# A change to a kernel

A Trainium2 kernel in raw Bass. Each change is traced through the code before it is run; then its result is given, and at the end why.

## The inputs

From the reference program:

~~~python
kernel_name = 'mk_xattn_ffn_d2_seqx_r8_758b27'
~~~

The reference program's inputs, by name, type and shape:

~~~text
x: float32 [32, 64, 512]
ctx_4096: float32 [32, 64, 512]
L0_ffn_lora_A: float32 [8, 16, 512]
L0_ffn_lora_B: float32 [8, 512, 16]
L0_ffn_W: float32 [512, 512]
L0_ffn_bias: float32 [512]
L0_ffn_lora_weights: float32 [8]
L1_xattn_Wq: float32 [512, 512]
L1_xattn_bq: float32 [512]
L1_xattn_Wk: float32 [512, 128]
L1_xattn_bk: float32 [128]
L1_xattn_Wv: float32 [512, 128]
L1_xattn_bv: float32 [128]
L1_xattn_Wo: float32 [512, 512]
L1_xattn_bo: float32 [512]
L1_ffn_gate_w: float32 [512, 8]
L1_ffn_up_w: float32 [512, 1024]
L1_ffn_down_w: float32 [1024, 512]
L1_ffn_fc1_w: float32 [512, 256]
L1_ffn_fc2_w: float32 [256, 512]
L1_ffn_expert_w: float32 [256, 256]
L1_ffn_ln_gamma: float32 [512]
L1_ffn_ln_beta: float32 [512]
~~~

## The kernel

This version passes the check below. Parts that the changes do not touch are left out, as marked.

~~~python
from contextlib import ExitStack
import concourse.bass as bass
import numpy as np
from concourse import mybir
ALU = mybir.AluOpType
ACT = mybir.ActivationFunctionType
AX = mybir.AxisListType
F32 = mybir.dt.float32
F32R = mybir.dt.float32r
BF16 = mybir.dt.bfloat16
P = 128
BATCHES, SEQ, D = 32, 64, 512
TOKENS = BATCHES * SEQ
NT = TOKENS // P
DC = D // P
TOP = 8
ADAPT, RANK = 8, 16
LORA_SCALE = 32 / RANK
NKV, GROUPS, HD = 8, 4, 16
KVW = NKV * HD
PAIRS = NKV // 2
PART = NKV // 2
INNER, LAT, EXPERTS = 1024, 256, 8
IC = INNER // P
EPS = 1e-5
PIECE = 1024
WARM = 5
HALF = D // 2
# ... lines 29 to 33 left out
SMALL = SEL0 + PAIRS * P
STACK = 2 * HD
GUARD = 3 * STACK
def transform(n, inputs, swapped):
    h = n // 2
    m = np.zeros((inputs, n))
    s = np.arange(inputs)
    for f in range(h + 1):
        m[:, f] = np.cos(2 * np.pi * ((f * s) % n) / n)
    for f in range(1, h):
        m[:, h + f] = -np.sin(2 * np.pi * ((f * s) % n) / n)
    return np.roll(m, h, axis=1) if swapped else m
# ... lines 46 to 59 left out
def constants():
# ... lines 61 to 64 left out
        rows = slice(SEQ * b, SEQ * b + SEQ)
# ... lines 66 to 74 left out
    small[:, HEAD0:HEAD0 + PART] = np.tile(np.repeat(np.eye(PART), HD, axis=0), (2, 1))
# ... lines 76 to 79 left out
    small[:, PAIR0:PAIR0 + 2] = np.tile(np.repeat(np.eye(2), HD, axis=0), (PAIRS, 1))
    small[:, HALF0], small[:, EPS0], small[:, MINUS0] = -0.5, EPS, -1.0
    return dft.astype(np.float32), small.astype(np.float32)
def wait(eng, sem, value):
    if not (isinstance(value, int) and value <= 0):
        eng.wait_ge(sem, value)
def build(nc, x, ctx_in, ctx_tr, lora_a, lora_bt, w0_t, b0, lora_w, wq, bq, wk, bk, wv, bv, wo, bo,
# ... lines 87 to 90 left out
    out_rows = out.rearrange("b s d -> (b s) d")
    x2_rows = nc.dram_tensor("x2_rows", [TOKENS, D], F32, kind="Internal").ap()
    with ExitStack() as ctx:
        def sb(name, shape, dt=F32, stack=ctx):
            return stack.enter_context(nc.sbuf_tensor(name, shape, dt))
        def sem(name):
            return ctx.enter_context(nc.semaphore(name))
        ps_a = ctx.enter_context(nc.psum_tensor("ps_a", [P, 1024], F32))
        ps_b = ctx.enter_context(nc.psum_tensor("ps_b", [P, 1024], F32))
        singles = [ctx.enter_context(nc.psum_tensor(f"bank{i}", [P, 512], F32)) for i in (4, 5)]
        wide = ctx.enter_context(nc.psum_tensor("wide", [P, 1024], F32))
        bank = [ps_a[:, 0:512], ps_a[:, 512:1024], ps_b[:, 0:512], ps_b[:, 512:1024],
                singles[0][:], singles[1][:], wide[:, 0:512], wide[:, 512:1024]]
        small = sb("small", [P, SEL0 - FIRST])
        ident = small[:, IDENT0 - FIRST:IDENT0 - FIRST + P]
# ... lines 106 to 112 left out
        gamma_all = sb("gamma_all", [P, D])
# ... lines 114 to 164 left out
        down_h, down_l = sb("down_h", [P, IC * D], F32R), sb("down_l", [P, IC * D], F32R)
# ... lines 166 to 170 left out
        q_stack = sb("q_stack", [P, PAIRS, D], F32R)
        kbd_b = sb("kbd_b", [P, 2, PART * SEQ], BF16)
        gmax = sb("gmax", [P, 2, 2, 2, PART])
        probs = sb("probs", [P, 2, PAIRS, GROUPS * SEQ])
# ... lines 175 to 181 left out
        x2_res, x3, x3b, x3c, xn4 = (sb(n, [P, D]) for n in ("x2_res", "x3", "x3b", "x3c", "xn4"))
        t4_h, t4_l = sb("t4_h", [P, D], F32R), sb("t4_l", [P, D], F32R)
        lg, rw = sb("lg", [P, TOP]), sb("rw", [P, 1])
        stage2 = sb("stage2", [P, INNER + 2 * D])
        act2, routed, z = stage2[:, 0:INNER], stage2[:, INNER:INNER + D], stage2[:, INNER + D:]
        ht_h, ht_l = sb("ht_h", [P, D], F32R), sb("ht_l", [P, D], F32R)
        bn4, mv4, va4, rs4 = (sb(n, [P, w]) for n, w in (("bn4", 6), ("mv4", 2), ("va4", 1), ("rs4", 1)))
        bn5, mv5, va5, rs5 = (sb(n, [P, w]) for n, w in (("bn5", 6), ("mv5", 2), ("va5", 1), ("rs5", 1)))
        SEMS = """stage2_in stage2_hi stage2_lo vbd_zero
# ... lines 191 to 204 left out
        S = {name: sem(name) for name in SEMS}
        x2_stored = (S["x2_stored"], S["x2_odd_stored"])
        block = ctx.enter_context(nc.Block())
        def cols(w, c, n):
            return w[:, c * n:(c + 1) * n]
        def rows(dram, t):
            return dram[bass.ts(t, P), :]
        LEAD = 3
        def pass1_loop(body, peeled=lambda i: None):
            for i in range(-LEAD, NT + 2):
                body(i)
                peeled(i)
        LORA_BANK, MERGE_BANK = (6, 7, 5, 6), (4, 3, 4, 3)
        def live(t):
            return not isinstance(t, int) or 0 <= t < NT
        LEAD2 = 4
        EARLY = NT - 2
        def early(i, later=0):
            return isinstance(i, int) and i == EARLY + later
        def turned_bank(t):
            return bank[4 if isinstance(t, int) and t == 0 else 5]
        def opening(i):
            return isinstance(i, int) and i == 1 - LEAD2
        def down_staged(i):
            return isinstance(i, int) and i < 3 - LEAD2
        def capped(n, t):
            return n * (min(max(t, 0), NT) if isinstance(t, int) else t)
        def pass2_loop(eng, body, peeled=lambda i: None):
            for i in range(1 - LEAD2, 2):
                body(i)
                peeled(i)
            with eng.Fori(2, NT - LEAD2) as i:
                body(i)
            for i in range(NT - LEAD2, NT + 1):
                body(i)
# ... lines 240 to 246 left out
        PIECES = []
# ... lines 248 to 254 left out
        FIRST_UP = 5
        stage_in = (S["stage_in"], S["stage_odd_in"])
        LANDED = [16 * sum(len(PIECES[m][0]) for m in range(n % 2, n + 1, 2)) for n in range(len(PIECES))]
        def piece_of(i):
            return i - 1 if 0 <= i - 1 < len(PIECES) else None
        @block.sync
        def _(sp):
# ... lines 262 to 270 left out
            def load2(t):
                if live(t):
                    if isinstance(t, int) and t < 2:
                        sp.wait_ge(x2_stored[t], 16)
                        sp.wait_ge(S["xn1_s"], NT)
                        sp.wait_ge(S["v_ps"], NT)
                    wait(sp, S["qx_ps"], t)
                    sp.dma_start(xn3[:], rows(x2_rows, t)).then_inc(S["tile_loaded"], 16)
                    wait(sp, S["ct_lo"], t)
                    sp.dma_start(ctx2[:], rows(turned_rows, t)).then_inc(S["ctx2_loaded"], 16)
# ... lines 281 to 309 left out
            def peeled(i):
                if i == -3:
                    sp.dma_start(gate_raw[:], gate_w.rearrange("(c p) n -> p c n", p=P)).then_inc(S["gate_in"], 16)
                    for tile, dram in ((b0_all[:], b0), (bq_all[:], bq), (bkv_all[:, 0:KVW], bk),
                                       (bkv_all[:, KVW:2 * KVW], bv), (bo_all[:], bo), (gamma_all[:], gamma),
                                       (beta_all[:], beta)):
                        sp.dma_start(tile, dram.rearrange("(a n) -> a n", a=1).to_broadcast([P, tile.shape[1]])
                                     ).then_inc(S["bcast_in"], 16)
            pass1_loop(body, peeled)
            def body2(i):
                if not isinstance(i, int) or i + 4 >= 2:
                    load2(i + 4)
                t = i + 2
                if live(t):
                    wait(sp, S["x3_s"], t)
                    if isinstance(t, int) and t == 0:
                        sp.wait_ge(S["sel_s"], 3)
                    sp.dma_start(x2_res[:], rows(x2_rows, t)).then_inc(S["res2_loaded"], 16)
                t = i - 1
                if live(t):
                    sp.wait_ge(S["o_s"], t + 1)
                    sp.dma_start(rows(out_rows, t), z[:]).then_inc(S["out_stored"], 16)
            def peeled2(i):
                if i == 1 - LEAD2:
                    for stored in x2_stored:
                        sp.wait_ge(stored, 8 * NT)
                    sp.wait_ge(S["stage_lo"], len(PIECES))
                    sp.dma_start(x2_res[GUARD:, :], small_in[GUARD:, SEL0:SMALL]).then_inc(S["sel_in"], 16)
                if down_staged(i):
                    c = i + LEAD2 - 1
                    wait(sp, S["stage2_lo"], c)
                    sp.dma_start(stage2[:].rearrange("p (c n) -> p c n", c=DC), down_v[:, DC * c:DC * (c + 1), :]
                                 ).then_inc(S["stage2_in"], 16)
            pass2_loop(sp, body2, peeled2)
            sp.wait_ge(S["out_stored"], 16 * NT)
        @block.scalar
        def _(act):
            def stack(out, halves, parts):
                for part in parts:
                    for p in range(PAIRS):
                        last = act.activation(out[STACK * part:STACK * (part + 1), p, :],
                                              halves[STACK * p:STACK * (p + 1), :].bitcast(F32), ACT.Copy)
                return last
            def context_high(t):
                if live(t):
                    act.wait_ge(S["ctx2_loaded"], 16 * (t + 1))
                    wait(act, S["kv_ps"], t)
                    act.activation(ct_h[:], ctx2[:], ACT.Copy).then_inc(S["ct_hi"], 1)
            def query_high(t):
                if live(t):
                    act.wait_ge(S["qx_ps"], t + 1)
                    wait(act, S["qy_ps"], t)
                    act.activation(xt_h[:], turned_bank(t), ACT.Copy).then_inc(S["qx_hi"], 1)
            def body(i):
# ... lines 364 to 423 left out
                if live(t):
                    act.wait_ge(S["ffn_ps"], t + 1)
                    wait(act, x2_stored[t % 2], 16 * (t // 2))
                    act.activation(x2s[t % 2][:], bank[7], ACT.Copy).then_inc(S["x2_raw"], 1)
                if early(i):
                    query_high(0)
            def peeled(i):
                if i == -1:
                    act.wait_ge(S["gate_in"], 16)
                    act.activation(rt_h[:, :, D:], gate_raw[:], ACT.Copy).then_inc(S["gate_split"], 1)
            pass1_loop(body, peeled)
            for c in range(2):
                act.wait_ge(S["ef_ps"], c + 1)
                act.activation(ex_fc2[:, c, :], bank[(3, 1)[c]], ACT.Copy).then_inc(S["ef_ready"], 1)
            act.wait_ge(S["x2_s"], NT)
            def body2(i):
                t = i + 1
                if live(t):
                    act.wait_ge(S["t4_ps"], t + 1)
                    wait(act, S["rt_out_ps"], 2 * t)
                    act.activation(t4_h[:], bank[4], ACT.Copy).then_inc(S["t4_hi"], 1)
                t = i + 3
                if live(t):
                    act.wait_ge(S["qkt_ps"], t + 1)
                    wait(act, S["kbd_s"], 3 * t)
                    act.activation(kt_h[:], bank[1][:, 0:P], ACT.Copy).then_inc(S["kt_hi"], 1)
                    wait(act, S["qt_lo"], t)
                    act.activation(qt_h[:], bank[0], ACT.Copy).then_inc(S["qt_hi"], 1)
                    wait(act, S["g_ps"], 2 * t)
                    act.activation(qt_b[:].rearrange("p b g q -> p g b q"),
                                   bank[0].rearrange("p (g b q) -> p g b q", g=GROUPS, b=2), ACT.Copy
                                   ).then_inc(S["qt_bs"], 1)
                t = i
                if live(t):
                    act.wait_ge(S["ht_ps"], 2 * t + 1)
                    wait(act, S["dn_ps"], 2 * t)
                    act.activation(ht_h[:], bank[5], ACT.Copy).then_inc(S["ht_hi"], 1)
                    wait(act, S["o_s"], t)
                    act.wait_ge(S["x3b_s"], t + 1)
                    act.activation(x3c[:], x3b[:], ACT.Copy).then_inc(S["x3c_s"], 1)
                context_high(i + 4)
                t = i + 3
                if live(t):
                    if isinstance(t, int) and t == 0:
                        for stored in x2_stored:
                            act.wait_ge(stored, 8 * NT)
                    wait(act, S["kbd_s"], 3 * t)
                    act.wait_ge(S["kt_hi"], t + 1)
# ... lines 472 to 478 left out
                if live(t):
                    act.wait_ge(S["y_s"], 2 * t + 2)
                    wait(act, S["wo_ps"], t)
                    act.activation(y_h[:], y_flat, ACT.Copy).then_inc(S["y_hi"], 1)
                t = i + 3
                if live(t):
                    stack(q_stack, qt_h, (1,))
                    act.wait_ge(S["qt_lo"], t + 1)
                    stack(q_stack, qt_l, (2,)).then_inc(S["qs_s"], 1)
                t = i + 1
                if live(t):
                    if isinstance(t, int) and t == 0:
                        act.wait_ge(S["stage2_lo"], 2)
                    wait(act, S["ht_ps"], 2 * t)
                    for c in range(2):
                        act.wait_ge(S["u_ps"], 2 * t + c + 1)
                        act.activation(act2[:, c * D:(c + 1) * D], bank[6 + c], ACT.Relu).then_inc(S["relu_s"], 1)
                t = i
                if live(t):
                    act.wait_ge(S["ht_ps"], 2 * t + 2)
                    act.wait_ge(S["dn_ps"], 2 * t + 1)
                    act.activation(ht_h[:], bank[5], ACT.Copy).then_inc(S["ht_hi"], 1)
                query_high(i + 4)
                t = i + 3
                if live(t):
# ... lines 504 to 510 left out
                    act.wait_ge(S["s_ps"], 2 * t + 1)
                    wait(act, S["pv_ps"], 2 * t)
                    act.activation(probs[:, 0].rearrange("p a b -> p (a b)"), wide[:], ACT.Exp, scale=HD ** -0.5
                                   ).then_inc(S["probs_s"], 1)
                if down_staged(i):
                    c = i + LEAD2 - 1
                    act.wait_ge(S["stage2_in"], 16 * (c + 1))
                    act.activation(down_h[:, DC * D * c:DC * D * (c + 1)], stage2[:], ACT.Copy).then_inc(S["stage2_hi"], 1)
                t = i + 1
                if live(t):
                    act.wait_ge(S["rt_out_ps"], 2 * t + 2)
                    wait(act, S["kv_s"], capped(1, t + 4))
                    act.wait_ge(S["rw_s"], t + 1)
                    wait(act, S["z_s"], t)
                    act.activation(routed[:, HALF:], bank[4][:, 0:HALF], ACT.Copy, scale=rw[:])
                    act.activation(routed[:, 0:HALF], bank[2][:, HALF:], ACT.Copy, scale=rw[:]).then_inc(S["routed_s"], 1)
                t = i + 3
                if live(t):
                    act.wait_ge(S["s_ps"], 2 * t + 2)
# ... lines 530 to 533 left out
        def _(pool):
            def rstd(t, mv, var, rs, n):
                pool.wait_ge(S[f"mv{n}_s"], t + 1)
                pool.tensor_tensor(var[:], mv[:, 1:2], eps, ALU.add).then_inc(S[f"va{n}_s"], 1)
                pool.wait_ge(S[f"va{n}_s"], t + 1)
                pool.tensor_tensor(rs[:], var[:], half, ALU.pow).then_inc(S[f"rs{n}_s"], 1)
            def normaliser(t, mv, var, rs, nm, nb, n):
                rstd(t, mv, var, rs, n)
                pool.tensor_tensor(nm[:], mv[:, 0:1], minus, ALU.mult).then_inc(S[f"nm{n}_s"], 1)
                pool.wait_ge(S[f"rs{n}_s"], t + 1)
                pool.wait_ge(S[f"nm{n}_s"], t + 1)
                pool.tensor_tensor(nb[:], nm[:], rs[:], ALU.mult).then_inc(S[f"nb{n}_s"], 1)
            pool.wait_ge(S["const_in"], 16)
            def body(i):
# ... lines 548 to 586 left out
                if live(t):
                    x2_t = x2s[t % 2]
                    pool.wait_ge(S["x2_raw"], t + 1)
                    pool.tensor_tensor(x2_t[:], x2_t[:], x1[t % 3][:], ALU.add).then_inc(S["x2_res"], 1)
                    pool.wait_ge(S["x2_res"], t + 1)
                    pool.tensor_tensor(x2_t[:], x2_t[:], b0_all[:], ALU.add).then_inc(S["x2_s"], 1)
            pass1_loop(body)
            pool.wait_ge(S["x2_s"], NT)
            heads = head_of.unsqueeze(2).to_broadcast([P, PART, SEQ])
            def body2(i):
                t = i - 1
                if live(t):
                    pool.wait_ge(S["zn_s"], t + 1)
                    pool.tensor_tensor(z[:], z[:], gamma_all[:], ALU.mult).then_inc(S["zg_s"], 1)
                    pool.wait_ge(S["zg_s"], t + 1)
                    pool.wait_ge(S["x3c_s"], t + 1)
                    pool.tensor_tensor(z[:], z[:], x3c[:], ALU.add).then_inc(S["o_s"], 1)
                t = i + 3
                if live(t):
                    def spread(out, kt, b):
                        k = kt[:, SEQ * b:SEQ * (b + 1)].bitcast(F32).unsqueeze(1).to_broadcast([P, PART, SEQ])
                        pool.tensor_tensor(out[:, b, :].rearrange("p (h k) -> p h k", h=PART), k, heads, ALU.mult
                                           ).then_inc(S["kbd_s"], 1)
                    pool.wait_ge(S["kt_hi"], t + 1)
                    wait(pool, S["g_ps"], 2 * t)
                    spread(kbd_b, kt_h, 0)
                    spread(kbd_b, kt_h, 1)
                t = i + 2
                if live(t):
                    pool.wait_ge(S["y_hi"], t + 1)
                    wait(pool, S["wo_ps"], t)
                    pool.tensor_tensor(y_l[:], y_flat, y_h[:].bitcast(F32),
                                       ALU.subtract).then_inc(S["y_lo"], 1)
                    pool.wait_ge(S["res2_loaded"], 16 * (t + 1))
                    pool.tensor_tensor(x2_res[:], x2_res[:], bo_all[:], ALU.add).then_inc(S["x2b_s"], 1)
                t = i + 4
                if live(t):
                    rstd(t, mv3, va3, rs3, 3)
                t = i + 1
                if live(t):
                    pool.wait_ge(S["x3_s"], t + 1)
                    wait(pool, S["x3c_s"], t)
                    pool.tensor_tensor(x3b[:], x3[:], beta_all[:], ALU.add).then_inc(S["x3b_s"], 1)
                t = i + 3
                if live(t):
                    pool.wait_ge(S["kp_s"], t + 1)
                    wait(pool, S["s_ps"], 2 * t)
                    pool.tensor_tensor(k_stack[0:GUARD].rearrange("r p b (h k) -> r (p b) h k", h=2),
                                       k_pairs.rearrange("r p (b k) -> r (p b) k", b=2).unsqueeze(2)
                                       .to_broadcast([GUARD, 2 * PAIRS, 2, SEQ]),
                                       head_of_pair[0:GUARD].unsqueeze(1).unsqueeze(3)
                                       .to_broadcast([GUARD, 2 * PAIRS, 2, SEQ]), ALU.mult).then_inc(S["kbd_s"], 1)
                t = i + 2
                if live(t):
                    rstd(t, mv4, va4, rs4, 4)
                t = i + 1
                if live(t):
                    pool.wait_ge(S["relu_s"], 2 * t + 2)
                    pool.tensor_tensor(act2[:], act2[:], act2[:], ALU.mult).then_inc(S["h_s"], 1)
                t = i
                if live(t):
                    rstd(t, mv5, va5, rs5, 5)
            pass2_loop(pool, body2)
        def wait_alone(eng, sem, value, done, times):
            value = value if isinstance(value, int) else eng.snap(eng.to_reg(value))
            eng.wait_ge(done, times)
            wait(eng, sem, value)
        @block.vector
        def _(dve):
            dve.memset(blank[:], 0.0).then_inc(S["blank_s"], 1)
            def context_low(t):
                if live(t):
                    dve.wait_ge(S["ct_hi"], t + 1)
                    wait(dve, S["kv_ps"], t)
                    dve.tensor_tensor(ct_l[:], ctx2[:], ct_h[:].bitcast(F32), ALU.subtract
                                      ).then_inc(S["ct_lo"], 1)
                    dve.wait_ge(S["tile_loaded"], 16 * (t + 1))
                    dve.bn_stats(bn3[:], xn3[:]).then_inc(S["bn3_s"], 1)
                    wait_alone(dve, S["bn3_s"], t + 1, S["x_loaded"], 16)
                    dve.bn_aggr(mv3[:], bn3[:]).then_inc(S["mv3_s"], 1)
            def normalised(t):
                if live(t):
                    dve.wait_ge(S["rs3_s"], t + 1)
                    dve.tensor_scalar(xn3[:], xn3[:], mv3[:, 0:1], rs3[:], ALU.subtract, ALU.mult
                                      ).then_inc(S["xn3_s"], 1)
            def keys_values(t):
                if live(t):
                    dve.wait_ge(S["kv_ps"], t + 1)
                    wait(dve, S["qkt_ps"], t)
                    wait(dve, S["vbd_s"], t)
                    dve.tensor_tensor(kv_sb[:], bank[2][:, 0:2 * KVW], bkv_all[:], ALU.add).then_inc(S["kv_s"], 1)
                    dve.wait_ge(S["qx_hi"], t + 1)
                    wait(dve, S["qy_ps"], t)
                    dve.tensor_tensor(xt_l[:], turned_bank(t), xt_h[:].bitcast(F32), ALU.subtract
                                      ).then_inc(S["qx_lo"], 1)
            def queries(t):
                if live(t):
                    dve.wait_ge(S["qy_ps"], t + 1)
                    wait(dve, S["qkt_ps"], t)
                    dve.tensor_tensor(q_sb[:].rearrange("p (g h d) -> p h g d", g=GROUPS, h=NKV),
                                      bank[0].rearrange("p (h g d) -> p h g d", g=GROUPS, h=NKV),
                                      bq_all[:].rearrange("p (h g d) -> p h g d", g=GROUPS, h=NKV), ALU.add
                                      ).then_inc(S["q_s"], 1)
# ... lines 690 to 756 left out
            def peeled(i):
                if i == -2:
                    dve.wait_ge(S["w0_in"], 16)
                    for c in range(DC):
                        dve.wait_ge(S["w0_ps"], c + 1)
                        dve.tensor_tensor(w0_sum[:, c, :], bank[LORA_BANK[c]], w0_sum[:, c, :], ALU.add
                                          ).then_inc(S["w0_add"], 1)
                if i == -1:
                    dve.wait_ge(S["gate_split"], 1)
                    dve.tensor_tensor(rt_l[:, :, D:], gate_raw[:], rt_h[:, :, D:].bitcast(F32), ALU.subtract
                                      ).then_inc(S["gate_split"], 1)
# ... lines 768 to 772 left out
            def merged(c):
                dve.wait_ge(S["rt_ps"], c + 1)
                dve.tensor_copy(rt_h[:, c, 0:D], bank[MERGE_BANK[c]]).then_inc(S["rt_hi"], 1)
                dve.wait_ge(S["rt_hi"], c + 1)
                dve.tensor_tensor(rt_l[:, c, 0:D], bank[MERGE_BANK[c]], rt_h[:, c, 0:D].bitcast(F32), ALU.subtract
                                  ).then_inc(S["rt_lo"], 1)
            merged(0)
            def maxima(t, b):
                dve.wait_ge(S["g_ps"], 2 * t + b + 1)
                for r in range(2):
                    dve.tensor_reduce(gmax[:, b, :, r, :],
                                      bank[r].rearrange("p (n h k) -> p n h k", n=2, h=PART), AX.X, ALU.max
                                      ).then_inc(S["gmax_s"], 1)
            def body2(i):
                t = i + 1
                if live(t):
                    dve.wait_ge(S["t4_hi"], t + 1)
                    wait(dve, S["rt_out_ps"], 2 * t)
                    dve.tensor_tensor(t4_l[:], bank[4], t4_h[:].bitcast(F32), ALU.subtract).then_inc(S["t4_lo"], 1)
                t = i + 3
                if live(t):
                    dve.wait_ge(S["kt_hi"], t + 1)
                    wait(dve, S["kbd_s"], 3 * t)
                    dve.tensor_tensor(kt_l[:], bank[1][:, 0:P], kt_h[:].bitcast(F32), ALU.subtract).then_inc(S["kt_lo"], 1)
                    dve.wait_ge(S["qt_bs"], t + 1)
                    wait(dve, S["qs_s"], t)
                    dve.tensor_tensor(qt_l[:], bank[0], qt_h[:].bitcast(F32), ALU.subtract).then_inc(S["qt_lo"], 1)
                t = i
                if live(t):
                    dve.wait_ge(S["ht_hi"], 2 * t + 1)
                    wait(dve, S["dn_ps"], 2 * t)
                    dve.tensor_tensor(ht_l[:], bank[5], ht_h[:].bitcast(F32), ALU.subtract).then_inc(S["ht_lo"], 1)
                t = i + 2
                if live(t):
                    wait(dve, S["wo_ps"], t)
                    for b in range(2):
                        part = bank[2 + b].rearrange("p (n g q) -> p n g q", n=2, g=GROUPS)
                        dve.wait_ge(S["pv_ps"], 2 * t + b + 1)
                        dve.reciprocal(y[:, :, b, :], part[:, 1]).then_inc(S["den_s"], 1)
                        dve.wait_ge(S["den_s"], 2 * t + b + 1)
                        dve.tensor_tensor(y[:, :, b, :], part[:, 0], y[:, :, b, :], ALU.mult).then_inc(S["y_s"], 1)
                t = i + 1
                if live(t):
                    wait_alone(dve, S["rt_out_ps"], 2 * t + 1, S["x_loaded"], 16)
                    dve.max(lg[:], bank[4][:, HALF:HALF + EXPERTS]).then_inc(S["top_s"], 1)
                    dve.wait_ge(S["top_s"], t + 1)
                    wait(dve, S["routed_s"], t)
                    dve.tensor_tensor(rw[:], lg[:, 0:1], lg[:, 1:2], ALU.add).then_inc(S["rw_s"], 1)
                t = i + 3
# ... lines 822 to 829 left out
                if live(t):
                    dve.wait_ge(S["wo_ps"], t + 1)
                    dve.wait_ge(S["x2b_s"], t + 1)
                    wait(dve, S["x3b_s"], t)
                    dve.tensor_tensor(x3[:], bank[2], x2_res[:], ALU.add).then_inc(S["x3_s"], 1)
                    dve.wait_ge(S["x3_s"], t + 1)
                    dve.bn_stats(bn4[:], x3[:]).then_inc(S["bn4_s"], 1)
                    wait_alone(dve, S["bn4_s"], t + 1, S["x_loaded"], 16)
                    dve.bn_aggr(mv4[:], bn4[:]).then_inc(S["mv4_s"], 1)
                t = i + 3
                if live(t):
                    maxima(t, 1)
                t = i
                if live(t):
                    dve.wait_ge(S["ht_hi"], 2 * t + 2)
                    dve.wait_ge(S["dn_ps"], 2 * t + 1)
                    dve.tensor_tensor(ht_l[:], bank[5], ht_h[:].bitcast(F32), ALU.subtract).then_inc(S["ht_lo"], 1)
                t = i + 2
                if live(t):
                    dve.wait_ge(S["rs4_s"], t + 1)
# ... lines 850 to 853 left out
                if live(t):
                    wait(dve, S["pv_ps"], 2 * t)
                    dve.wait_ge(S["kv_s"], t + 1)
                    for b in range(2):
# ... lines 858 to 861 left out
                    if isinstance(t, int) and t == 0:
# ... lines 863 to 866 left out
                        zeros = zero_col[GUARD:, :].unsqueeze(2).to_broadcast([P - GUARD, PAIRS, D])
                        dve.tensor_tensor(q_stack[GUARD:], zeros, zeros, ALU.mult).then_inc(S["sel_s"], 1)
                keys_values(i + 4)
                if opening(i):
# ... lines 871 to 873 left out
                if live(t):
                    dve.wait_ge(S["dn_ps"], 2 * t + 2)
                    dve.wait_ge(S["routed_s"], t + 1)
                    wait(dve, S["out_stored"], 16 * t)
                    dve.tensor_tensor(z[:], bank[3], routed[:], ALU.add).then_inc(S["z_s"], 1)
                    dve.wait_ge(S["z_s"], t + 1)
                    dve.bn_stats(bn5[:], z[:]).then_inc(S["bn5_s"], 1)
                    wait_alone(dve, S["bn5_s"], t + 1, S["x_loaded"], 16)
                    dve.bn_aggr(mv5[:], bn5[:]).then_inc(S["mv5_s"], 1)
                queries(i + 4)
                if down_staged(i):
# ... lines 885 to 887 left out
                    dve.tensor_tensor(down_l[:, part], stage2[:], down_h[:, part].bitcast(F32), ALU.subtract
                                      ).then_inc(S["stage2_lo"], 1)
                t = i
                if live(t):
                    dve.wait_ge(S["rs5_s"], t + 1)
                    dve.tensor_scalar(z[:], z[:], mv5[:, 0:1], rs5[:], ALU.subtract, ALU.mult).then_inc(S["zn_s"], 1)
            pass2_loop(dve, body2)
        @block.tensor
        def _(pe):
            def split_product(out_ps, w_hi, w_lo, m_hi, m_lo, start, stop):
                pe.matmul(out_ps, w_hi, m_hi, start=start, stop=False)
                pe.matmul(out_ps, w_hi, m_lo, start=False, stop=False)
                return pe.matmul(out_ps, w_lo, m_hi, start=False, stop=stop)
# ... lines 901 to 919 left out
            def queries(t):
                if live(t):
                    pe.wait_ge(S["qx_lo"], t + 1)
                    wait(pe, S["gmax_s"], 4 * t)
                    for c in range(DC):
                        last = split_product(bank[0], cols(xt_h, c, P), cols(xt_l, c, P),
                                             cols(wq_h, c, D), cols(wq_l, c, D), c == 0, c == DC - 1)
                    last.then_inc(S["qy_ps"], 1)
            def transform(out_ps, col, src):
                for b in range(2):
                    k = slice(SEQ * b, SEQ * (b + 1))
                    last = pe.matmul(out_ps[:, D * b:D * (b + 1)], dft[k, col:col + P], src[k, :], start=True, stop=True)
                return last
# ... lines 933 to 1000 left out
            def peeled(i):
                if i == -2:
                    pe.wait_ge(S["bt_ready"], 1)
                    for c in range(DC):
                        if c == 3:
                            pe.wait_ge(S["w0_add"], 1)
                        pe.matmul(bank[LORA_BANK[c]], cols(a_raw, c, P), b_t[:], start=True, stop=True
                                  ).then_inc(S["w0_ps"], 1)
# ... lines 1009 to 1016 left out
            def merge(c):
                for k in range(2):
                    last = pe.matmul(bank[MERGE_BANK[c]], fc1_t[:, k, P * c:P * (c + 1)], ex_fc2[:, k, :],
                                     start=(k == 0), stop=(k == 1))
                last.then_inc(S["rt_ps"], 1)
            pe.wait_ge(S["ef_ready"], 2)
            pe.wait_ge(S["qx_lo"], 1)
            merge(0)
            pe.wait_ge(S["x2_s"], NT)
            pe.wait_ge(S["stage_lo"], len(PIECES))
            def routed_part(t, lo, hi, out_ps):
                for c in range(DC):
                    last = split_product(out_ps[:, 0:hi - lo], cols(t4_h, c, P), cols(t4_l, c, P),
                                         rt_h[:, c, lo:hi], rt_l[:, c, lo:hi], c == 0, c == DC - 1)
                last.then_inc(S["rt_out_ps"], 1)
            def spin(n):
                for _ in range(n):
                    pe.matmul(bank[6], cols(wq_h, 0, P), cols(wq_h, 0, D), start=True, stop=True)
            def turn(i):
                return i if isinstance(i, int) else None
            def body2(i):
                t = i + 1
                if live(t):
                    pe.wait_ge(S["xn4_s"], t + 1)
                    wait(pe, S["routed_s"], t)
                    for c in range(DC):
                        last = pe.transpose(cols(bank[4], c, P), cols(xn4, c, P), ident)
                    last.then_inc(S["t4_ps"], 1)
                t = i + 3
                if live(t):
# ... lines 1047 to 1049 left out
                    for g in range(GROUPS):
                        pe.transpose(cols(bank[0], g, P), cols(q_sb, g, P), ident)
                    pe.transpose(bank[1][:, 0:P], kv_sb[:, 0:KVW], ident).then_inc(S["qkt_ps"], 1)
                t = i
                if live(t):
                    pe.wait_ge(S["h_s"], t + 1)
                    wait(pe, S["qx_lo"], capped(1, t + 4))
                    for c in range(DC):
                        last = pe.transpose(cols(bank[5], c, P), cols(act2, c, P), ident)
                    last.then_inc(S["ht_ps"], 1)
                t = i + 2
                if live(t):
                    pe.wait_ge(S["vbd_s"], t + 1)
                    wait(pe, S["kv_s"], capped(1, t + 2))
                    wait(pe, S["z_s"], t - 2)
                    if isinstance(t, int) and t == 0:
                        pe.wait_ge(S["rt_lo"], DC)
                    for b in range(2):
                        pe.wait_ge(S["probs_s"], 2 * t + b + 1)
                        for n in range(2):
                            for p in range(PAIRS):
                                lhs = ones_bd if n else vbd[:, b, p].rearrange("k h d -> k (h d)")
                                last = pe.matmul(bank[2 + b][32 * p:32 * (p + 1), 256 * n:256 * (n + 1)], lhs,
                                                 probs[:, b, p, :], start=True, stop=True)
                        last.then_inc(S["pv_ps"], 1)
                t = i + 1
                if live(t):
# ... lines 1077 to 1085 left out
                def rough_scores(b):
                    for n in range(2):
                        for r in range(2):
                            k = slice(SEQ * r, SEQ * (r + 1))
                            last = pe.matmul(bank[r][:, HALF * n:HALF * (n + 1)],
                                             qt_b[k, b, 2 * n:2 * n + 2, :].rearrange("p g q -> p (g q)"), kbd_b[k, b, :],
                                             start=True, stop=True)
                    last.then_inc(S["g_ps"], 1)
                def down(t, part):
                    for c in range(DC):
                        last = split_product(bank[3], cols(ht_h, c, P), cols(ht_l, c, P),
                                             cols(down_h, DC * part + c, D), cols(down_l, DC * part + c, D),
                                             part == 0 and c == 0, part == 1 and c == DC - 1)
                    last.then_inc(S["dn_ps"], 1)
                t = i + 3
                if live(t):
                    pe.wait_ge(S["kbd_s"], 3 * t + 2)
# ... lines 1103 to 1106 left out
                if opening(i):
                    merge(1)
                t = i
                if live(t):
                    if isinstance(t, int) and t == 0:
                        pe.wait_ge(S["stage2_lo"], 2)
                    if turn(t) == NT - 1:
                        spin(12)
                    pe.wait_ge(S["ht_lo"], 2 * t + 1)
                    wait(pe, S["y_s"], capped(2, t + 3))
                    down(t, 0)
                t = i + 2
# ... lines 1119 to 1124 left out
                                             cols(wo_h, g, D), cols(wo_l, g, D), g == 0, g == GROUPS - 1)
                    last.then_inc(S["wo_ps"], 1)
                t = i
                if live(t):
                    for c in range(DC):
                        last = pe.transpose(cols(bank[5], c, P), cols(act2, DC + c, P), ident)
                    last.then_inc(S["ht_ps"], 1)
                t = i + 3
                if live(t):
                    pe.wait_ge(S["gmax_s"], 4 * t + 2)
                    rough_scores(1)
                t = i + 1
                if live(t):
                    wait(pe, S["x3_s"], capped(1, t + 2))
                    routed_part(t, 0, HALF, bank[2][:, HALF:])
                keys_values(i + 4)
# ... lines 1141 to 1150 left out
                    for c in (2, 3):
                        pe.wait_ge(S["rt_lo"], c - 1)
                        merge(c)
                t = i
                if live(t):
                    pe.wait_ge(S["ht_lo"], 2 * t + 2)
                    down(t, 1)
                def scores(t, b):
                    for p in range(PAIRS):
                        last = pe.matmul(wide[:, 256 * p:256 * (p + 1)], k_stack[:, p, b, :],
                                         q_stack[:, p, :].rearrange("r (g b q) -> r g b q", g=GROUPS, b=2)[:, :, b, :],
                                         start=True, stop=True)
                    last.then_inc(S["s_ps"], 1)
# ... lines 1164 to 1166 left out
                if live(t):
# ... lines 1168 to 1170 left out
                    pe.wait_ge(S["ngm_s"], t + 1)
                    wait(pe, S["relu_s"], 2 * (t - 1))
                    scores(t, 0)
                queries(i + 4)
# ... lines 1175 to 1179 left out
_INS = ["x", "ctx_4096", "ctx_turned", "L0_ffn_lora_A", "L0_ffn_lora_B", "L0_ffn_W", "L0_ffn_bias", "L0_ffn_lora_weights",
# ... lines 1181 to 1183 left out
def kernel(**inputs):
# ... lines 1185 to 1201 left out
    for name, a in named:
        arrays[f"in_{name}"] = a
        args.append(nc.dram_tensor(f"in_{name}", a.shape, _mybir.dt.from_np(a.dtype), kind="ExternalInput").ap())
    out = nc.dram_tensor("out", (BATCHES, SEQ, D), _mybir.dt.float32, kind="ExternalOutput").ap()
# ... lines 1206 to 1208 left out
~~~

## The check

Each version is built for the chip and then run in the instruction-level simulator with its race detector on. The run must end, and the outputs must be finite and agree with the reference within bounds. A version can fail by a data race, a semaphore race, a deadlock, NaN or inf, wrong values, a read of memory that it has not written, or a refusal by the build. The simulator fills memory that was never written with NaN and refuses most reads of bytes that still belong to an earlier tile.

## Change 1, to the kernel above

~~~diff
--- before.py
+++ after.py
@@ -221,6 +221,22 @@
         EARLY = NT - 2
         def early(i, later=0):
             return isinstance(i, int) and i == EARLY + later
+        def final(t):
+            return isinstance(t, int) and t == NT - 1
+        def closing(i):
+            return isinstance(i, int) and i == NT - 2
+        def act_of(t):
+            return probs[:, 0].rearrange("p a b -> p (a b)") if final(t) else act2
+        def routed_of(t):
+            return probs[:, 1, 0:2].rearrange("p a b -> p (a b)") if isinstance(t, int) and t == NT - 2 else routed
+        def z_of(t):
+            return probs[:, 1, 2:4].rearrange("p a b -> p (a b)") if final(t) else z
+        def ht_of(t, part):
+            return (q_stack[:, 2 * part, :], q_stack[:, 2 * part + 1, :]) if final(t) else (ht_h[:], ht_l[:])
+        def ht_bank(t, part):
+            return bank[part if final(t) else 5]
+        def down_bank(t):
+            return bank[6 if final(t) else 3]
         def turned_bank(t):
             return bank[4 if isinstance(t, int) and t == 0 else 5]
         def opening(i):
@@ -328,7 +344,7 @@
                 t = i - 1
                 if live(t):
                     sp.wait_ge(S["o_s"], t + 1)
-                    sp.dma_start(rows(out_rows, t), z[:]).then_inc(S["out_stored"], 16)
+                    sp.dma_start(rows(out_rows, t), z_of(t)).then_inc(S["out_stored"], 16)
             def peeled2(i):
                 if i == 1 - LEAD2:
                     for stored in x2_stored:
@@ -436,6 +452,11 @@
                 act.wait_ge(S["ef_ps"], c + 1)
                 act.activation(ex_fc2[:, c, :], bank[(3, 1)[c]], ACT.Copy).then_inc(S["ef_ready"], 1)
             act.wait_ge(S["x2_s"], NT)
+            def hidden_high(t, part):
+                act.wait_ge(S["ht_ps"], 2 * t + part + 1)
+                if not final(t):
+                    wait(act, S["dn_ps"], 2 * t + part)
+                act.activation(ht_of(t, part)[0], ht_bank(t, part), ACT.Copy).then_inc(S["ht_hi"], 1)
             def body2(i):
                 t = i + 1
                 if live(t):
@@ -454,10 +475,9 @@
                                    bank[0].rearrange("p (g b q) -> p g b q", g=GROUPS, b=2), ACT.Copy
                                    ).then_inc(S["qt_bs"], 1)
                 t = i
-                if live(t):
-                    act.wait_ge(S["ht_ps"], 2 * t + 1)
-                    wait(act, S["dn_ps"], 2 * t)
-                    act.activation(ht_h[:], bank[5], ACT.Copy).then_inc(S["ht_hi"], 1)
+                if live(t) and not final(t):
+                    hidden_high(t, 0)
+                if live(t):
                     wait(act, S["o_s"], t)
                     act.wait_ge(S["x3b_s"], t + 1)
                     act.activation(x3c[:], x3b[:], ACT.Copy).then_inc(S["x3c_s"], 1)
@@ -489,15 +509,15 @@
                 if live(t):
                     if isinstance(t, int) and t == 0:
                         act.wait_ge(S["stage2_lo"], 2)
-                    wait(act, S["ht_ps"], 2 * t)
+                    wait(act, *((S["pv_ps"], 2 * NT) if final(t) else (S["ht_ps"], 2 * t)))
                     for c in range(2):
                         act.wait_ge(S["u_ps"], 2 * t + c + 1)
-                        act.activation(act2[:, c * D:(c + 1) * D], bank[6 + c], ACT.Relu).then_inc(S["relu_s"], 1)
-                t = i
-                if live(t):
-                    act.wait_ge(S["ht_ps"], 2 * t + 2)
-                    act.wait_ge(S["dn_ps"], 2 * t + 1)
-                    act.activation(ht_h[:], bank[5], ACT.Copy).then_inc(S["ht_hi"], 1)
+                        act.activation(act_of(t)[:, c * D:(c + 1) * D], bank[6 + c], ACT.Relu).then_inc(S["relu_s"], 1)
+                t = i
+                if live(t) and not final(t):
+                    hidden_high(t, 1)
+                if closing(i):
+                    hidden_high(NT - 1, 0)
                 query_high(i + 4)
                 t = i + 3
                 if live(t):
@@ -521,9 +541,13 @@
                     act.wait_ge(S["rt_out_ps"], 2 * t + 2)
                     wait(act, S["kv_s"], capped(1, t + 4))
                     act.wait_ge(S["rw_s"], t + 1)
-                    wait(act, S["z_s"], t)
-                    act.activation(routed[:, HALF:], bank[4][:, 0:HALF], ACT.Copy, scale=rw[:])
-                    act.activation(routed[:, 0:HALF], bank[2][:, HALF:], ACT.Copy, scale=rw[:]).then_inc(S["routed_s"], 1)
+                    wait(act, *((S["pv_ps"], 2 * NT) if isinstance(t, int) and t == NT - 2 else
+                                (S["z_s"], t - 1 if final(t) else t)))
+                    act.activation(routed_of(t)[:, HALF:], bank[4][:, 0:HALF], ACT.Copy, scale=rw[:])
+                    act.activation(routed_of(t)[:, 0:HALF], bank[2][:, HALF:], ACT.Copy, scale=rw[:]
+                                   ).then_inc(S["routed_s"], 1)
+                if closing(i):
+                    hidden_high(NT - 1, 1)
                 t = i + 3
                 if live(t):
                     act.wait_ge(S["s_ps"], 2 * t + 2)
@@ -595,7 +619,7 @@
             heads = head_of.unsqueeze(2).to_broadcast([P, PART, SEQ])
             def body2(i):
                 t = i - 1
-                if live(t):
+                if live(t) and not final(t):
                     pool.wait_ge(S["zn_s"], t + 1)
                     pool.tensor_tensor(z[:], z[:], gamma_all[:], ALU.mult).then_inc(S["zg_s"], 1)
                     pool.wait_ge(S["zg_s"], t + 1)
@@ -642,7 +666,7 @@
                 t = i + 1
                 if live(t):
                     pool.wait_ge(S["relu_s"], 2 * t + 2)
-                    pool.tensor_tensor(act2[:], act2[:], act2[:], ALU.mult).then_inc(S["h_s"], 1)
+                    pool.tensor_tensor(act_of(t), act_of(t), act_of(t), ALU.mult).then_inc(S["h_s"], 1)
                 t = i
                 if live(t):
                     rstd(t, mv5, va5, rs5, 5)
@@ -783,6 +807,12 @@
                     dve.tensor_reduce(gmax[:, b, :, r, :],
                                       bank[r].rearrange("p (n h k) -> p n h k", n=2, h=PART), AX.X, ALU.max
                                       ).then_inc(S["gmax_s"], 1)
+            def hidden_low(t, part):
+                dve.wait_ge(S["ht_hi"], 2 * t + part + 1)
+                if not final(t):
+                    wait(dve, S["dn_ps"], 2 * t + part)
+                high, low = ht_of(t, part)
+                dve.tensor_tensor(low, ht_bank(t, part), high.bitcast(F32), ALU.subtract).then_inc(S["ht_lo"], 1)
             def body2(i):
                 t = i + 1
                 if live(t):
@@ -798,10 +828,8 @@
                     wait(dve, S["qs_s"], t)
                     dve.tensor_tensor(qt_l[:], bank[0], qt_h[:].bitcast(F32), ALU.subtract).then_inc(S["qt_lo"], 1)
                 t = i
-                if live(t):
-                    dve.wait_ge(S["ht_hi"], 2 * t + 1)
-                    wait(dve, S["dn_ps"], 2 * t)
-                    dve.tensor_tensor(ht_l[:], bank[5], ht_h[:].bitcast(F32), ALU.subtract).then_inc(S["ht_lo"], 1)
+                if live(t) and not final(t):
+                    hidden_low(t, 0)
                 t = i + 2
                 if live(t):
                     wait(dve, S["wo_ps"], t)
@@ -840,10 +868,11 @@
                 if live(t):
                     maxima(t, 1)
                 t = i
-                if live(t):
-                    dve.wait_ge(S["ht_hi"], 2 * t + 2)
-                    dve.wait_ge(S["dn_ps"], 2 * t + 1)
-                    dve.tensor_tensor(ht_l[:], bank[5], ht_h[:].bitcast(F32), ALU.subtract).then_inc(S["ht_lo"], 1)
+                if live(t) and not final(t):
+                    hidden_low(t, 1)
+                if closing(i):
+                    hidden_low(NT - 1, 0)
+                    hidden_low(NT - 1, 1)
                 t = i + 2
                 if live(t):
                     dve.wait_ge(S["rs4_s"], t + 1)
@@ -874,10 +903,11 @@
                 if live(t):
                     dve.wait_ge(S["dn_ps"], 2 * t + 2)
                     dve.wait_ge(S["routed_s"], t + 1)
-                    wait(dve, S["out_stored"], 16 * t)
-                    dve.tensor_tensor(z[:], bank[3], routed[:], ALU.add).then_inc(S["z_s"], 1)
+                    if not final(t):
+                        wait(dve, S["out_stored"], 16 * t)
+                    dve.tensor_tensor(z_of(t), down_bank(t), routed_of(t), ALU.add).then_inc(S["z_s"], 1)
                     dve.wait_ge(S["z_s"], t + 1)
-                    dve.bn_stats(bn5[:], z[:]).then_inc(S["bn5_s"], 1)
+                    dve.bn_stats(bn5[:], z_of(t)).then_inc(S["bn5_s"], 1)
                     wait_alone(dve, S["bn5_s"], t + 1, S["x_loaded"], 16)
                     dve.bn_aggr(mv5[:], bn5[:]).then_inc(S["mv5_s"], 1)
                 queries(i + 4)
@@ -888,7 +918,15 @@
                     dve.tensor_tensor(down_l[:, part], stage2[:], down_h[:, part].bitcast(F32), ALU.subtract
                                       ).then_inc(S["stage2_lo"], 1)
                 t = i
-                if live(t):
+                if final(t):
+                    dve.wait_ge(S["mv5_s"], NT)
+                    dve.scalar_tensor_tensor(z_of(t), z_of(t), mv5[:, 0:1], gamma_all[:], ALU.subtract, ALU.mult
+                                             ).then_inc(S["zn_s"], 1)
+                    dve.wait_ge(S["zn_s"], NT)
+                    dve.wait_ge(S["rs5_s"], NT)
+                    dve.wait_ge(S["x3c_s"], NT)
+                    dve.scalar_tensor_tensor(z_of(t), z_of(t), rs5[:], x3c[:], ALU.mult, ALU.add).then_inc(S["o_s"], 1)
+                elif live(t):
                     dve.wait_ge(S["rs5_s"], t + 1)
                     dve.tensor_scalar(z[:], z[:], mv5[:, 0:1], rs5[:], ALU.subtract, ALU.mult).then_inc(S["zn_s"], 1)
             pass2_loop(dve, body2)
@@ -1034,6 +1072,21 @@
                     pe.matmul(bank[6], cols(wq_h, 0, P), cols(wq_h, 0, D), start=True, stop=True)
             def turn(i):
                 return i if isinstance(i, int) else None
+            def turned_hidden(t, part):
+                pe.wait_ge(S["h_s"], t + 1)
+                if not final(t):
+                    wait(pe, S["qx_lo"], capped(1, t + 4))
+                for c in range(DC):
+                    done = pe.transpose(cols(ht_bank(t, part), c, P), cols(act_of(t), DC * part + c, P), ident)
+                done.then_inc(S["ht_ps"], 1)
+            def down(t, part):
+                pe.wait_ge(S["ht_lo"], 2 * t + part + 1)
+                high, low = ht_of(t, part)
+                for c in range(DC):
+                    done = split_product(down_bank(t), cols(high, c, P), cols(low, c, P),
+                                         cols(down_h, DC * part + c, D), cols(down_l, DC * part + c, D),
+                                         part == 0 and c == 0, part == 1 and c == DC - 1)
+                done.then_inc(S["dn_ps"], 1)
             def body2(i):
                 t = i + 1
                 if live(t):
@@ -1051,12 +1104,8 @@
                         pe.transpose(cols(bank[0], g, P), cols(q_sb, g, P), ident)
                     pe.transpose(bank[1][:, 0:P], kv_sb[:, 0:KVW], ident).then_inc(S["qkt_ps"], 1)
                 t = i
-                if live(t):
-                    pe.wait_ge(S["h_s"], t + 1)
-                    wait(pe, S["qx_lo"], capped(1, t + 4))
-                    for c in range(DC):
-                        last = pe.transpose(cols(bank[5], c, P), cols(act2, c, P), ident)
-                    last.then_inc(S["ht_ps"], 1)
+                if live(t) and not final(t):
+                    turned_hidden(t, 0)
                 t = i + 2
                 if live(t):
                     pe.wait_ge(S["vbd_s"], t + 1)
@@ -1091,12 +1140,6 @@
                                              qt_b[k, b, 2 * n:2 * n + 2, :].rearrange("p g q -> p (g q)"), kbd_b[k, b, :],
                                              start=True, stop=True)
                     last.then_inc(S["g_ps"], 1)
-                def down(t, part):
-                    for c in range(DC):
-                        last = split_product(bank[3], cols(ht_h, c, P), cols(ht_l, c, P),
-                                             cols(down_h, DC * part + c, D), cols(down_l, DC * part + c, D),
-                                             part == 0 and c == 0, part == 1 and c == DC - 1)
-                    last.then_inc(S["dn_ps"], 1)
                 t = i + 3
                 if live(t):
                     pe.wait_ge(S["kbd_s"], 3 * t + 2)
@@ -1107,12 +1150,9 @@
                 if opening(i):
                     merge(1)
                 t = i
-                if live(t):
+                if live(t) and not final(t):
                     if isinstance(t, int) and t == 0:
                         pe.wait_ge(S["stage2_lo"], 2)
-                    if turn(t) == NT - 1:
-                        spin(12)
-                    pe.wait_ge(S["ht_lo"], 2 * t + 1)
                     wait(pe, S["y_s"], capped(2, t + 3))
                     down(t, 0)
                 t = i + 2
@@ -1125,10 +1165,8 @@
                                              cols(wo_h, g, D), cols(wo_l, g, D), g == 0, g == GROUPS - 1)
                     last.then_inc(S["wo_ps"], 1)
                 t = i
-                if live(t):
-                    for c in range(DC):
-                        last = pe.transpose(cols(bank[5], c, P), cols(act2, DC + c, P), ident)
-                    last.then_inc(S["ht_ps"], 1)
+                if live(t) and not final(t):
+                    turned_hidden(t, 1)
                 t = i + 3
                 if live(t):
                     pe.wait_ge(S["gmax_s"], 4 * t + 2)
@@ -1151,10 +1189,15 @@
                     for c in (2, 3):
                         pe.wait_ge(S["rt_lo"], c - 1)
                         merge(c)
-                t = i
-                if live(t):
-                    pe.wait_ge(S["ht_lo"], 2 * t + 2)
+                if closing(i):
+                    turned_hidden(NT - 1, 0)
+                t = i
+                if live(t) and not final(t):
                     down(t, 1)
+                if closing(i):
+                    turned_hidden(NT - 1, 1)
+                    down(NT - 1, 0)
+                    down(NT - 1, 1)
                 def scores(t, b):
                     for p in range(PAIRS):
                         last = pe.matmul(wide[:, 256 * p:256 * (p + 1)], k_stack[:, p, b, :],
~~~

### Trace

1. Hunks in order.
   - Helpers `final` (t == 15), `closing` (i == 14), `act_of`, `routed_of`, `z_of`, `ht_of`, `ht_bank`, `down_bank`: last-tile storage moves to `probs`, `q_stack` and banks 0, 1, 6.
   - SP: stores `z_of(t)`.
   - ACT: `hidden_high`; tile 15's two copies move to i=14; relu writes `act_of`, waiting `pv_ps` for tile 15; `routed_of` with changed waits.
   - Pool: the gamma/x3c block skips tile 15; the square uses `act_of`.
   - DVE: `hidden_low`; both tile 15 calls at i=14; z in `z_of(15)` without the `out_stored` wait; two `scalar_tensor_tensor` finish tile 15 and increment `zn_s` and `o_s`.
   - PE: `turned_hidden` and `down` hoisted; tile 15's transposes and down products move to i=14; `spin(12)` goes.

2. Loop values: NT=16, LEAD2=4. Python trips are -3..1, `Fori(2, 12)`, then 12..16. Does a special case fall in the register loop? Tile 14 uses `routed_of` at i=13 (ACT) and i=14 (DVE), and tile 15 is handled from i=14 on, all integers. In a middle trip such as i=5 every helper returns the old operand. The waits become `2 * t + part + 1` on `ht_ps`, `ht_hi`, `ht_lo` and `2 * t + part` on `dn_ps`, which reproduce the deleted values. PE part 1 gains repeats of waits already passed in part 0.

3. Shapes. `probs[:, 0]` is [128,4,256], flattened to 1024 fp32 = INNER. `probs[:, 1, 0:2]` and `[2:4]` give 512 each. `q_stack[:, k, :]` is [128,512] F32R, like `ht_h`. `cols` slices these APs normally. No allocation is added. The transposes use fp32 input into fp32 banks. ACT and DVE read PSUM, and Pool touches only `probs` in SBUF.

4. Is `probs[:, 0]` free when ACT's relu of tile 15 writes it at i=14? Its last reader is PE's pv(15), b=0, at i=13. ACT waits `S["pv_ps"], 2 * NT` = 32, the final increment. Exp for tile 15 was issued on ACT at i=12 and was read after `probs_s`. The dropped `ht_ps` wait protected `act2`, which tile 15 no longer writes. Pool squares in place after `relu_s` 32, and PE transposes after `h_s` 16. Closed.

5. `routed_of(14)` writes `probs[:, 1, 0:2]` at i=13. ACT waits `pv_ps` 32. Can that deadlock? PE's pv(15) precedes `routed_part(14, 0, HALF)` in the same trip. It needs `probs_s` 32 from ACT's i=12 work, and `z_s` 13 from DVE's i=12 work, so it does not need this ACT copy. For tile 15, `routed` was last read by z(13), which is `z_s` 14; the wait is `t - 1` = 14. Tile 14 sits elsewhere, so `z_s` 15 is unnecessary.

6. Banks 0 and 1 for tile 15's transposes: who read them last? Tile 15's queries and rough scores occupied them at i=11 and i=12, read by ACT and by DVE's `maxima`. Before `scores(15, 0)` PE waits `S["ngm_s"], t + 1` = 16. The ngm producer is in left-out lines. Printed evidence also suffices: DVE increments `y_s` for tile 15 at i=13, after both `maxima(15)` calls on its strict FIFO queue, and PE's `down(14, 0)` waits `y_s` 32 before `turned_hidden(15, 0)`. The ACT reads of banks 0 and 1 for tile 15 at i=12 precede its exp, whose `probs_s` 32 PE waits at i=13. Later users at i=13 and 14 are banks 2 to 7 only.

7. `q_stack` as the hi/lo pair: its last reader is `scores(15, 1)` at i=12. ACT already waited `s_ps` 32 there, and the write waits `ht_ps` 31, later in PE order. DVE writes planes 1 and 3 after `ht_hi` 31 and 32. The rows from `GUARD` on are overwritten too, but no live tile reads their old contents after i=12. Parts 0 and 1 have separate planes, so removing the `dn_ps` wait exposes nothing.

8. `down_bank(15)` = bank 6. Its previous reader is relu c=0 of tile 15. PE passed `h_s` 16, which Pool raised after `relu_s` 32. Bank 6 gets start at part 0, c=0 and stop at part 1, c=3. With `spin` gone nothing else starts in it. By the Trainium skill's PSUM page a first matmul clears bits only in its own bank, so bank 3's group for tile 14 is intact when PE resumes it with `down(14, 1)` after writing bank 0.

9. Deadlock walk at i=14. PE: `turned_hidden(14,0)` makes `ht_ps` 29, `down(14,0)` makes `dn_ps` 29, `turned_hidden(14,1)` makes 30. `turned_hidden(15,0)` needs `h_s` 16: ACT relu needs only u_ps 31, 32, and sits before `hidden_high(14,1)`; Pool reaches the square after `x3b` of tile 15, which needs `x3c_s` 15, given by ACT earlier in the trip after `o_s` 14. So `ht_ps` becomes 31. `down(14,1)` needs `ht_lo` 30, from ACT and DVE part 1 of tile 14, neither of which waits for tile 15's turned data. Then `ht_ps` reaches 32. ACT's routed(15) needs `rt_out_ps` 32 (PE passed it), `rw_s` 16 (DVE's earlier block) and `z_s` 14, then `hidden_high(15,1)`. DVE's two `hidden_low(15, ...)` calls stand before z(14). Does anybody they depend on need `z_s` 15? ACT asks for 14 only. The chain ends.

10. Counters: `ht_hi`, `ht_lo`, `ht_ps` and `dn_ps` all run 29, 30 for tile 14 and 31, 32 for tile 15, in one engine's order each. At i=15 the `not final` guards prevent a second round.

11. z at i=15: DVE waits `dn_ps` 32 and `routed_s` 16, and writes `probs[:, 1, 2:4]`, whose PE reader ended with `pv_ps` 32, awaited by DVE for y and implied here. The output DMA of tile 14 reads `z`, a different buffer, so dropping `out_stored` is safe. `mv5` is rewritten after `rs5_s` 15, so Pool's read is over. `z_s` is waited before `bn_stats`, and `mv5_s` 16 before the first `scalar_tensor_tensor`.

12. Is the arithmetic equal? First (z - mean) * gamma, then times rs5 plus `x3c`, which holds x3 + beta. The old result was (z - mean) * rs * gamma + x3c: equal apart from rounding. `zn_s`, `rs5_s` and `x3c_s` are all waited at 16. `gamma_all` is new to DVE; Pool has been using it after its load, and DVE follows Pool through `rs5_s` 15. Both ops have SBUF inputs starting at partition 0, so the two-quadrant hang on the Trainium skill's VectorE page does not apply.

13. `o_s` now has two producers: Pool for 1..15, DVE for 16. Could DVE's increment satisfy a wait for 15? ACT's `x3c` of tile 15 waits `o_s` 15, DVE waits `x3c_s` 16 before incrementing, so Pool's 15th comes first. SP waits 15 and then 16, and its last DMA reads `z_of(15)` after the final DVE write. The closing wait is the full 256 on `out_stored`.

14. Weighing: left-out parts of body2 hide the up-projection waits, but the diff does not alter them. The riskiest new access is the transposes into banks 0 and 1, closed by `wait(pe, S["y_s"], capped(2, t + 3))`; the mixed `o_s` is closed by `dve.wait_ge(S["x3c_s"], NT)`. No fault was met, so the forecast is a clean run.

Verdict before the run: it passes the check (chance of passing: 88 in 100).

### Result

The version passed the check. It also gave the right result on a Trainium2 chip.

## Why change 1 passed

A near version failed with a semaphore race:

~~~text
SemaphoreRace: DVE (I-3619) increments semaphore 175:zg_s from 15 to 16 and is not ordered after Pool (I-2161)'s wait for it >= 15, which can be met by Pool (I-2159) (incremented it to 15) and also by this update: on hardware the wait may pass after either.
~~~

From that version to this one:

~~~diff
--- before.py
+++ after.py
@@ -922,6 +922,6 @@
                     dve.wait_ge(S["mv5_s"], NT)
                     dve.scalar_tensor_tensor(z_of(t), z_of(t), mv5[:, 0:1], gamma_all[:], ALU.subtract, ALU.mult
-                                             ).then_inc(S["zg_s"], 1)
-                    dve.wait_ge(S["zg_s"], NT)
+                                             ).then_inc(S["zn_s"], 1)
+                    dve.wait_ge(S["zn_s"], NT)
                     dve.wait_ge(S["rs5_s"], NT)
                     dve.wait_ge(S["x3c_s"], NT)
~~~

The riskiest spot is the new DVE finish of tile 15, which overlaps Pool's finish of tile 14 at i=15. Pool multiplies `z` by gamma, increments `zg_s` to 15, and waits for 15 before adding `x3c`.

In the near version DVE's first `scalar_tensor_tensor` also incremented `zg_s`. What precedes it (`dn_ps` 32, `routed_s` 16, `mv5_s` 16) follows neither that Pool multiply nor its wait. The `rs5_s` and `x3c_s` waits for 16 come only afterwards. DVE's increment could therefore help meet Pool's wait. The message names this: DVE's update of `zg_s` is not ordered after Pool's wait for 15, which Pool's I-2159 was meant to meet. On a chip the add could then start before the multiply has finished (not run).

The passing lines use `.then_inc(S["zn_s"], 1)` and `dve.wait_ge(S["zn_s"], NT)`. DVE alone increments `zn_s` for every tile, so its 16th increment follows its 15th, and `zg_s` stays with Pool.

`o_s` does change producer, but DVE's increment follows `dve.wait_ge(S["x3c_s"], NT)`. ACT's copy behind that wait itself waited for `o_s` 15, so Pool's 15th increment always lands first. The rule behind the message: an increment able to meet another engine's wait in place of one that the wait counts must be ordered after that wait or after the increments that the wait counts.

The trace in hindsight. Step 13 came closest to deciding it: it tested the mixed producers of `o_s` and closed them through `x3c_s`. The same question was never put to the semaphore between the two new DVE instructions; step 12 only recorded that "`zn_s`, `rs5_s` and `x3c_s` are all waited at 16".

Step 9 is false in "ACT relu needs only u_ps 31, 32": for tile 15 it first waits `pv_ps` 32, as step 4 says. The deadlock result is unchanged, since PE's pv work for tile 15 is at i=13.

Steps 4, 6 and 7 rest partly on left-out exp and score lines, and step 12 on an unprinted gamma load wait. The check and the chip run support their outcome for this version.

To carry over. When the last trip's work moves to another engine, list for each semaphore it increments who else increments it and who waits on it; for a second producer, look for a printed wait placing its increment after each wait that it could meet in place of a counted increment, or after the increments that such a wait counts.
